# A change to a kernel

A Trainium2 kernel in raw Bass. Each change is traced through the code before it is run; then its result is given, and at the end why.

## The inputs

From the reference program:

~~~python
kernel_name = 'mk_macaron_d4_jaxref_r8_7e680e'
~~~

The reference program's inputs, by name, type and shape:

~~~text
L0_attn_x: float32 [4, 1024, 128]
L0_attn_Wq: float32 [128, 128]
L0_attn_Wk: float32 [128, 128]
L0_attn_Wv: float32 [128, 128]
L0_attn_Wfc: float32 [128, 128]
L0_ffn_router_w: float32 [8, 128]
L0_ffn_w1: float32 [8, 512, 128]
L0_ffn_b1: float32 [8, 512]
L0_ffn_w2: float32 [8, 128, 512]
L0_ffn_b2: float32 [8, 128]
L1_attn_w_qkv: float32 [128, 384]
L1_attn_w_out: float32 [128, 128]
L1_attn_b_out: float32 [128]
L1_ffn_w_gate: int32 [384, 128]
L1_ffn_w_up: int32 [384, 128]
L1_ffn_w_down: int32 [128, 384]
L2_attn_Wq: float32 [128, 128]
L2_attn_bq: float32 [128]
L2_attn_Wk: float32 [128, 128]
L2_attn_bk: float32 [128]
L2_attn_Wv: float32 [128, 128]
L2_attn_bv: float32 [128]
L2_attn_gamma: float32 []
L2_ffn_router_w: float32 [128, 8]
L2_ffn_router_b: float32 [8]
L2_ffn_w1: float32 [8, 128, 512]
L2_ffn_b1: float32 [8, 512]
L2_ffn_w2: float32 [8, 512, 128]
L2_ffn_b2: float32 [8, 128]
L3_attn_time_maa_x: float32 [128]
L3_attn_time_maa_w: float32 [128]
L3_attn_time_maa_k: float32 [128]
L3_attn_time_maa_v: float32 [128]
L3_attn_time_maa_r: float32 [128]
L3_attn_time_maa_g: float32 [128]
L3_attn_time_maa_w1: float32 [128, 160]
L3_attn_time_maa_w2: float32 [5, 32, 128]
L3_attn_time_decay: float32 [128]
L3_attn_time_decay_w1: float32 [128, 64]
L3_attn_time_decay_w2: float32 [64, 128]
L3_attn_time_faaaa: float32 [16, 8]
L3_attn_W_r: float32 [128, 128]
L3_attn_W_k: float32 [128, 128]
L3_attn_W_v: float32 [128, 128]
L3_attn_W_g: float32 [128, 128]
L3_attn_W_o: float32 [128, 128]
L3_attn_ln_gamma: float32 [128]
L3_attn_ln_beta: float32 [128]
L3_ffn_W_r: float32 [128, 128]
L3_ffn_W_k: float32 [128, 128]
L3_ffn_W_v: float32 [128, 128]
L3_ffn_mu_r: float32 [128]
L3_ffn_mu_k: float32 [128]
~~~

## The kernel

This version passes the check below. Parts that the changes do not touch are left out, as marked.

~~~python
from contextlib import ExitStack
import numpy as np
import concourse.bass as bass
import concourse.mybir as mybir
F32 = mybir.dt.float32
BF16 = mybir.dt.bfloat16
I32 = mybir.dt.int32
U32 = mybir.dt.uint32
ALU = mybir.AluOpType
ACT = mybir.ActivationFunctionType
AX = mybir.AxisListType
P = 128
B, S, D = 4, 1024, 128
T = B * S
CH = 512
# ... lines 16 to 92 left out
    n.banks = st.enter_context(nc.psum_tensor("bank", [P, 8, 512], F32))
    n.bank = [n.banks[:, i, :] for i in range(8)]
# ... lines 95 to 109 left out
class Norm:
    def __init__(self, nc, st, net, tag, dest, route, across=False, settled=False, joint=False, deep=False):
# ... lines 112 to 116 left out
        self.nc, self.net, self.dest, self.route = nc, net, dest, route
# ... lines 118 to 158 left out
    def view(self, t, c, width=D):
        if self.across:
            return t[:].rearrange("p (b n d) -> p b n d", b=B, d=width)[:, :, bass.ds(c, 1), :].rearrange(
# ... lines 162 to 167 left out
    def tile_at(self, c, i):
        return i * (NTT // B) + c if self.across else c * TPC + i
    def view3(self, t, c):
        if self.across:
            return t.rearrange("p (b n) r -> p b n r", b=B)[:, :, c, :]
# ... lines 173 to 293 left out
        nc, net = self.nc, self.net
# ... lines 295 to 394 left out
        nc, net = self.nc, self.net
# ... lines 396 to 456 left out
def every_sequence(body):
    for b in range(B):
# ... lines 459 to 746 left out
H = 16
HD = D // H
# ... lines 749 to 756 left out
    def __init__(self, nc, st, net, tag, dest, bank, across=False, bufs=3):
        self.nc, self.net, self.BUFS = nc, net, bufs
# ... lines 759 to 1064 left out
def swiglu_stage(nc, net, tag, src, dest, router, preload=(), after_experts=False):
# ... lines 1066 to 1245 left out
TPB = S // P
# ... lines 1247 to 1249 left out
NS = 6
KROWS = NS * HD
# ... lines 1252 to 1254 left out
LEAD = 2
# ... lines 1256 to 1259 left out
def slot(t, h, start, rows):
    at = (h // 2 % 2) * GROUP_ROWS + start
    return t[at:at + rows, (h // 4 * 2 + h % 2) % QRING, :]
NLOADS = len(Q_RUNS) + len(K_RUNS)
def load_head(net, sp, q_parts, k_parts, b, h):
    for parts, t, runs in ((q_parts, net.Q, Q_RUNS), (k_parts, net.K, K_RUNS)):
        for at, count, p, step in runs:
            rows = parts[p:p + (count if step else 1), h * HD:(h + 1) * HD, b * S:(b + 1) * S]
            sp.dma_start(slot(t, h, at * HD, count * HD),
                         rows if step else rows.broadcast_to([count, HD, S])).then_inc(net.heads_loaded[h % HRING], 16)
def rope_stage(nc, net, tag, src, q_parts, k_parts):
    with Scope(nc) as st:
# ... lines 1272 to 1288 left out
        def _(sp):
# ... lines 1290 to 1301 left out
            for hf in range(HPB):
                sp.wait_ge(stored[hf], 16 * 2 * NPART * B)
# ... lines 1304 to 1336 left out
        def _(pool):
            nc.gpsimd.memset(net.v1[:], 1.0).then_inc(set_up, 1)
            nc.gpsimd.memset(net.K[:], 1.0)
            nc.gpsimd.memset(net.Q[:], 0.0).then_inc(heads_clear, 1)
# ... lines 1341 to 1362 left out
def attention_stage(nc, net, tag, dest, q_parts, k_parts, router):
    with Scope(nc) as st:
# ... lines 1365 to 1368 left out
        PAIRS = TPB // 2
# ... lines 1370 to 1373 left out
        UNITS = B * H
        MCOLS = MROWS * TPB
# ... lines 1376 to 1378 left out
        nm = part.sb("nm", [P, NMRING, TPB])
        rem = part.sb("m_rem", [P, 2, TPB])
        mcols = part.sb("m_cols", [P, NMRING, MROWS, TPB], BF16)
        ident16 = part.sb("ident16", [P, P], BF16)
        mparts = part.sb("m_parts", [MCOLS, 2, P], BF16)
        rd = part.sb("rden", [P, 2, TPB, HEADS_SUMMED])
        vb = part.sb("vb", [P, H, TPB, VCOL])
        sums = part.sb("sums", [P, CH])
        pv_sel = part.sb("pv_sel", [P, HPB * SUM_COLS])
        o = part.sb("o", [P, 2, TPB, D])
# ... lines 1389 to 1392 left out
        (sel_loaded, v_clear, v_ready, a_ready, a_used, nm_split, split_step, s_ready, s_used, pv_step, sums_kept,
         over_step, y_added) = (part.sem(k) for k in (
             "sel_loaded", "v_clear", "v_ready", "a_ready", "a_used", "nm_split", "split_step", "s_ready", "s_used",
# ... lines 1396 to 1399 left out
        def a_bank(n):
            return net.banks[:, 2 * (n % 2):2 * (n % 2) + 2, :]
# ... lines 1402 to 1416 left out
        def ahead(b, h):
            if h < H:
                return b, h
            return None if is_last(b, B) else (b + 1, h - H)
        def before(b, h):
            if h > 0:
                return b, h - 1
            return None if is_first(b) else (b - 1, H - 1)
        def chunk(b, hf):
            return b * HPB + hf
        def p_at(b, h, kt):
            return ((b * H + h) * TPB + kt) % RING
        a_place, s_place = {}, {("max", 0, 0): 0}
        for v in range(LEAD):
            for qt in range(TPB):
                a_place["row", *divmod(v, H), qt] = len(a_place)
        for u in range(UNITS):
            b, h = divmod(u, H)
            for kt in range(TPB):
                if u + LEAD < UNITS:
                    a_place["row", *divmod(u + LEAD, H), kt] = len(a_place)
                for hf in range(HPB):
                    s_place["score", b, h, kt, hf] = len(s_place)
                if kt == TURN_AT and u + 1 < UNITS:
                    s_place["max", *divmod(u + 1, H)] = len(s_place)
                if kt == GATHER_AT and u > 0 and closes((u - 1) % H):
                    a_place["sums", *divmod(u - 1, H)] = len(a_place)
                if kt == END_AT and b > 0:
                    if h in (0, 1):
                        s_place["o", b - 1, h] = len(s_place)
                    if h in (2, 3):
                        a_place["y", b - 1, h - 2] = len(a_place)
                    if h in (5, 7):
                        s_place["xn", b - 1, h // 7] = len(s_place)
        a_place["sums", B - 1, H - 1] = len(a_place)
        for hf in range(HPB):
            s_place["o", B - 1, hf] = len(s_place)
        for hf in range(HPB):
            a_place["y", B - 1, hf] = len(a_place)
        for hf in range(HPB):
            s_place["xn", B - 1, hf] = len(s_place)
        @block.sync
        def _(sp):
            def rows(b, h):
                sp.wait_ge(s_used, s_place["max", b, h] + 1)
                for n in range(MROWS):
                    dst = slot(net.Q, h, KROWS + n, 1).rearrange("r (a t) -> r a t", t=P)
                    sp.dma_start(dst, mparts[n * TPB:(n + 1) * TPB, h % 2, :]).then_inc(m_rows[h % 2], 16)
            def body(b):
                for h in range(H):
                    rows(b, h)
                    fetched = ahead(b, h + HRING - 1)
                    if fetched:
                        last = before(b, h)
                        if last:
                            sp.wait_ge(s_ready, s_place["score", *last, TPB - 1, HPB - 1] + 1)
                        load_head(net, sp, q_parts, k_parts, *fetched)
            sp.dma_start(pv_sel[:], net.ins["pv_sel"]).then_inc(sel_loaded, 16)
            weights = expert_weights(net, "L2")
            for dst, w in weights:
                sp.dma_start(dst[:], w).then_inc(experts, 16)
            every_sequence(body)
            sp.wait_ge(experts, 16 * len(weights))
            for n in range(HRING):
                sp.wait_ge(loaded[n], 16 * NLOADS * B * H // HRING)
            for n in range(2):
                sp.wait_ge(m_rows[n], 16 * MROWS * B * H // 2)
        @block.tensor
        def _(pe):
            def take_a(n):
                need(pe, a_used, n - 1)
                return a_bank(n)
            def take_s(n):
                need(pe, s_used, n - 2)
                return s_bank(n)
            def big(b, h, qt, hf):
                if qt == 0 and hf == 0:
                    pe.wait_ge(loaded[h % HRING], (b * (H // HRING) + h // HRING + 1) * 16 * NLOADS)
                n = a_place["row", b, h, qt]
                out = take_a(n) if hf == 0 else a_bank(n)
                ins = nc.tensor.matmul(out[:, hf, :], slot(net.Q, h, 0, KROWS)[:, qt * P:(qt + 1) * P],
# ... lines 1498 to 1503 stand in the diff
                pe.wait_ge(nm_split, v + 1)
                nc.tensor.matmul(out[0:MCOLS, 0:P], mcols[:, v % NMRING].rearrange("p n q -> p (n q)"), ident16[:],
                                 start=True, stop=True).then_inc(s_ready, 1)
            def small(b, h, kt, hf):
                if kt == 0 and hf == 0:
                    pe.wait_ge(m_rows[h % 2], (b * (H // 2) + h // 2 + 1) * 16 * MROWS)
                out = take_s(s_place["score", b, h, kt, hf])
                nc.tensor.matmul(out[:], slot(net.K, h, 0, KROWS + MROWS)[:, kt * P:(kt + 1) * P],
                                 slot(net.Q, h, 0, KROWS + MROWS)[:, hf * CH:(hf + 1) * CH],
                                 start=True, stop=True).then_inc(s_ready, 1)
            def pv(row):
                unit, half = divmod(row, TPB)
                pair, half = divmod(half, 2)
                b, h = divmod(unit, H)
                if pair == 0 and half == 0:
                    pe.wait_ge(v_ready, unit + 1)
                    need(pe, sums_kept, closed(unit - 1))
                if half == 0:
                    pe.wait_ge(s_used, s_place["score", b, h, 2 * pair + 1, HPB - 1] + 1)
                cols = slice(half * CH // 2, (half + 1) * CH // 2)
                for odd in range(2):
                    kt = 2 * pair + odd
                    for hf in range(HPB):
                        at = (odd * HPB + hf) * VCOL
                        q = pT[:, p_at(b, h, kt), hf * CH:(hf + 1) * CH]
                        ins = nc.tensor.matmul(pv_bank[at:at + VCOL, cols], vb[:, h, kt, :], q[:, cols],
                                               start=(opens(h) and pair == 0 and half == 0), stop=(closes(h) and pair == PAIRS - 1),
                                               skip_group_check=True)
                if half == 1:
                    ins.then_inc(pv_step, 1)
            def gather(b, h):
                done = closed(b * H + h)
                if done == 1:
                    pe.wait_ge(sel_loaded, 16)
                pe.wait_ge(sums_kept, done)
                out = take_a(a_place["sums", b, h])
                W = HPB * SUM_COLS
                for i in range(TPC):
                    ins = nc.tensor.matmul(out[:, 0, i * W:(i + 1) * W], sums[:, i * P:(i + 1) * P],
                                           pv_sel[:], start=True, stop=True)
                ins.then_inc(a_ready, 1)
            def turn_o(b, hf):
                out = take_s(s_place["o", b, hf])
                pe.wait_ge(a_used, a_place["sums", b, H - 1] + 1)
                for i in range(TPC):
                    ins = nc.tensor.transpose(out[:, i * P:(i + 1) * P], o[:, b % 2, i * HPB + hf, :], net.ident[:])
                ins.then_inc(s_ready, 1)
            def project(b, hf):
                out = take_a(a_place["y", b, hf])
                pe.wait_ge(s_used, s_place["o", b, hf] + 1)
                for i in range(TPC):
                    t = slice(hf * CH + i * P, hf * CH + (i + 1) * P)
                    ins = nc.tensor.matmul(out[:, 0, i * P:(i + 1) * P], oT[:, t], net.L1_wout[:], start=True, stop=True)
                ins.then_inc(a_ready, 1)
            def turn_norm(b, hf):
                out = take_s(s_place["xn", b, hf])
                pe.wait_ge(norm.xn_ready, chunk(b, hf) + 1)
                rows = norm.turned_rows(chunk(b, hf))
                for i in range(TPC):
                    ins = nc.tensor.transpose(out[:, i * P:(i + 1) * P], rows[:, i, :], net.ident[:])
                ins.then_inc(s_ready, 1)
            def end_of_sequence(b, h):
                if h in (0, 1):
                    turn_o(b, h)
                if h in (2, 3):
                    project(b, h - 2)
                if h in (5, 7):
                    turn_norm(b, h // 7)
            def body(b):
                if is_first(b):
                    for h in range(LEAD):
                        for qt in range(TPB):
                            for hf in range(HPB):
                                big(b, h, qt, hf)
                            if h == 1 and qt == 3:
                                turn(b, 0)
                for h in range(H):
                    fetched, last, turned = ahead(b, h + LEAD), before(b, h), ahead(b, h + 1)
                    for kt in range(TPB):
# ... lines 1583 to 1588 stand in the diff
                        if (b * H + h) * TPB + kt >= PV_LAG:
                            pv((b * H + h) * TPB + kt - PV_LAG)
                        if kt == GATHER_AT and last and closes(last[1]):
                            gather(*last)
                        if kt == END_AT and not is_first(b):
                            end_of_sequence(b - 1, h)
            every_sequence(body)
            for row in range(UNITS * TPB - PV_LAG, UNITS * TPB):
                pv(row)
            gather(B - 1, H - 1)
            for h in range(H):
                end_of_sequence(B - 1, h)
        @block.scalar
        def _(act):
            def exp(b, h, kt):
                need(act, pv_step, ((b * H + h) * TPB + kt - RING) // 2 + 1)
                for hf in range(HPB):
                    n = s_place["score", b, h, kt, hf]
                    act.wait_ge(s_ready, n + 1)
                    nc.scalar.activation(pT[:, p_at(b, h, kt), hf * CH:(hf + 1) * CH], s_bank(n), ACT.Exp,
                                         scale=HD ** -0.5).then_inc(s_used, 1)
            def keep_max(b, h):
                n = s_place["max", b, h]
                need(act, m_rows[h % 2], (b * (H // 2) + h // 2) * 16 * MROWS)
                act.wait_ge(s_ready, n + 1)
                nc.scalar.activation(mparts[:, h % 2, :], s_bank(n)[0:MCOLS, 0:P], ACT.Copy).then_inc(s_used, 1)
            def evacuate(b, h):
                done = closed(b * H + h)
                act.wait_ge(pv_step, (b * H + h + 1) * PAIRS)
                if done > 1:
                    u = b * H + h - span(h)[2]
                    act.wait_ge(a_ready, a_place["sums", *divmod(u, H)] + 1)
                nc.scalar.activation(sums[:], pv_bank[:], ACT.Copy).then_inc(sums_kept, 1)
            def keep_o(b, hf):
                n = s_place["o", b, hf]
                if b > 0:
                    act.wait_ge(a_ready, a_place["y", b - 1, hf] + 1)
                act.wait_ge(s_ready, n + 1)
                nc.scalar.activation(oT[:, hf * CH:(hf + 1) * CH], s_bank(n), ACT.Copy).then_inc(s_used, 1)
            def keep_norm(b, hf):
                n = s_place["xn", b, hf]
                act.wait_ge(s_ready, n + 1)
                nc.scalar.activation(norm.view(dest, chunk(b, hf)), s_bank(n).rearrange("p (t d) -> p t d", d=D),
                                     ACT.Copy).then_inc(s_used, 1)
            def spread(b, hf, i):
                c = chunk(b, hf)
                if i == 0:
                    act.wait_ge(norm.shift_ready, c + 1)
                    if c > 0:
                        act.wait_ge(s_ready, s_place["xn", *divmod(c - 1, HPB)] + 1)
                rows, x = norm.turned_rows(c), norm.view(net.x, c)
                ins = nc.scalar.activation(rows[:, i, :], x[:, i, :], ACT.Identity, bias=norm.small(norm.shifts, c)[:, i:i + 1],
                                           scale=norm.rstd_at(c)[:, i:i + 1])
                if i == TPC - 1:
                    ins.then_inc(norm.xn_ready, 1)
            def end_of_sequence(b, h, kt):
                if kt == END_AT and h in (0, 1):
                    keep_o(b, h)
                if kt >= 4 and h in (4, 6):
                    spread(b, h // 6, kt - 4)
                if kt == END_AT and h in (5, 7):
                    keep_norm(b, h // 7)
            def body(b):
                if is_first(b):
                    keep_max(b, 0)
                for h in range(H):
                    last, turned = before(b, h), ahead(b, h + 1)
                    for kt in range(TPB):
                        exp(b, h, kt)
                        if kt == TURN_AT and turned:
                            keep_max(*turned)
                        if kt == PV_LAG - 1 and last and closes(last[1]):
                            evacuate(*last)
                        if not is_first(b):
                            end_of_sequence(b - 1, h, kt)
            every_sequence(body)
            evacuate(B - 1, H - 1)
            for h in range(H):
                for kt in range(TPB):
                    end_of_sequence(B - 1, h, kt)
        @block.gpsimd
        def _(pool):
            def split_max(b, h):
# ... lines 1672 to 1676 left out
                pool.wait_ge(a_used, a_place["row", b, h, TPB - 1] + 1)
# ... lines 1678 to 1684 left out
            def copy_v(b, h):
                need(pool, pv_step, ((b - 1) * H + h + 1) * PAIRS)
                nc.gpsimd.tensor_copy(vb[:, h, :, span(h)[1] * V1:(span(h)[1] + 1) * V1],
                                      net.v1[:, bass.ds(b * TPB, TPB), h * (HD + 1):(h + 1) * (HD + 1)]).then_inc(v_ready, 1)
# ... lines 1689 to 1693 left out
            def add_bias(b, hf):
# ... lines 1695 to 1697 left out
                pool.wait_ge(a_used, a_place["y", b, hf] + 1)
                nc.gpsimd.tensor_tensor(x3, x3, b_out, ALU.add).then_inc(norm.x_whole, 1)
            def body(b):
                if is_first(b):
# ... lines 1702 to 1704 left out
                    for h in range(LEAD):
                        copy_v(b, h)
                    split_max(b, 0)
                    for h in range(LEAD, AHEAD):
                        copy_v(b, h)
                    for h in range(1, LEAD - 1):
                        split_max(b, h)
                for h in range(H):
                    done, copied = ahead(b, h + LEAD - 1), ahead(b, h + AHEAD)
# ... lines 1714 to 1720 left out
            for h in range(H):
                end_of_sequence(B - 1, h)
        @block.vector
        def _(dve):
            def largest(b, h, qt):
                v, n = b * H + h, a_place["row", b, h, qt]
# ... lines 1727 to 1729 left out
                nc.vector.tensor_reduce(nm[:, v % NMRING, qt:qt + 1], a_bank(n).rearrange("p a t -> p (a t)"), AX.X, ALU.max,
                                        negate=True).then_inc(a_used, 1)
            def over(b, h):
                g, at, size = span(h)
                n = a_place["sums", b, h]
# ... lines 1735 to 1738 left out
                pv = a_bank(n)[:, 0, 0:TPC * HPB * SUM_COLS].rearrange(
# ... lines 1740 to 1744 left out
                nc.vector.tensor_tensor(o[:, b % 2, :, first:first + size * HD].rearrange("p t (s d) -> p t s d", d=HD),
                                        pv[:, :, :, 0:HD],
                                        bcast(rden.rearrange("p t (s a) -> p t s a", a=1), [P, TPB, size, HD]),
                                        ALU.mult).then_inc(a_used, 1)
            def end_of_sequence(b, h, qt):
                if qt == END_AT and h in (2, 3):
                    c, n = chunk(b, h - 2), a_place["y", b, h - 2]
                    x = net.x[:, bass.ds(c * CH, CH)]
                    dve.wait_ge(a_ready, n + 1)
                    nc.vector.tensor_tensor(x, x, a_bank(n)[:, 0, :], ALU.add).then_inc(a_used, 1)
# ... lines 1755 to 1760 left out
            def body(b):
                if is_first(b):
                    for h in range(LEAD):
                        for qt in range(TPB):
                            largest(b, h, qt)
                for h in range(H):
                    fetched, last = ahead(b, h + LEAD), before(b, h)
                    for qt in range(TPB):
# ... lines 1769 to 1775 left out
            over(B - 1, H - 1)
            for h in range(H):
                for qt in range(TPB):
                    end_of_sequence(B - 1, h, qt)
# ... lines 1780 to 1784 left out
        self.nc, self.net = nc, net
# ... lines 1786 to 1816 left out
def decay_stage(nc, net, tag, src, dest, router):
    with Scope(nc) as st:
# ... lines 1819 to 1822 left out
        qT, kT, qd, kd = (part.sb(k, [P, 2, B, P]) for k in ("qT", "kT", "qd", "kd"))
        kb, aT = part.sb("kb", [P, B, D]), part.sb("aT", [P, B, P])
        v1, state = part.sb("v1", [P, 2, B, W1]), part.sb("state", [P, 2, B, W1])
        den, rden, y = part.sb("den", [P, B]), part.sb("rden", [P, B]), part.sb("y", [P, B, D])
# ... lines 1827 to 1841 left out
        def _(pe):
# ... lines 1843 to 1847 left out
            def rows(n):
                need(pe, kv_biased, n)
                need(pe, carried, 2 * n)
                for b in range(B):
# ... lines 1852 to 1854 left out
            def scores(n):
                pe.wait_ge(qk_kept, 2 * (n + 1))
                need(pe, divided, 2 * n)
                for b in range(B):
# ... lines 1859 to 1861 left out
            def update(n):
                pe.wait_ge(weighted, n + 1)
                for b in range(B):
# ... lines 1865 to 1867 left out
            def sums(n):
# ... lines 1869 to 1871 left out
                for b in range(B):
# ... lines 1873 to 1882 left out
            for n in range(NCH):
                sums(n)
# ... lines 1885 to 1933 left out
        def _(dve):
            def weight(n):
# ... lines 1936 to 1947 left out
                nc.vector.tensor_tensor(qd[:, n % 2], qT[:, n % 2], bcast(q_power.rearrange("p (a t) -> p a t", a=1), [P, B, P]),
# ... lines 1949 to 1951 left out
            def decay(n):
                dve.wait_ge(a_ready, n + 1)
                nc.vector.tensor_tensor(aT[:], num_bank[0][:].rearrange("p (b t) -> p b t", b=B),
                                        bcast(w_decay.rearrange("p (a t) -> p a t", a=1), [P, B, P]),
# ... lines 1956 to 1963 left out
            def divide(n):
# ... lines 1965 to 1967 left out
                for m in range(2):
                    sums = num_bank[m][:, 0:2 * W1].rearrange("p (b e) -> p b e", b=2)
                    ins = nc.vector.tensor_scalar(den[:, 2 * m:2 * m + 2], sums[:, :, D], DEN_EPS, None, ALU.add)
# ... lines 1971 to 1974 left out
                for m in range(2):
                    sums = num_bank[m][:, 0:2 * W1].rearrange("p (b e) -> p b e", b=2)
                    steps.then(nc.vector.tensor_tensor(
                        pair(y, m), sums[:, :, 0:D],
# ... lines 1979 to 2009 left out
def rwkv_ffn_stage(nc, net, tag, src, dest, weights, out=None):
# ... lines 2011 to 2156 left out
NMIX = 5
# ... lines 2158 to 2162 left out
        self.net = net
# ... lines 2164 to 2180 left out
def time_mix_stage(nc, net, tag, src, dest, weights):
    with Scope(nc) as st:
        norm = Norm(nc, st, net, tag, dest, False)
        part = Part(nc, st, tag)
        W, K, V, R, G = range(NMIX)
# ... lines 2186 to 2193 left out
        S_t = part.sb("S", [P, HD, CH + 1])
# ... lines 2195 to 2213 left out
        MIX_BANK = {W: g_bank, K: k_bank, V: v_bank, R: r_bank, G: g_bank}
# ... lines 2215 to 2220 left out
        def _(pe):
# ... lines 2222 to 2228 left out
            def mix(c, f):
                pe.wait_ge(m_kept, 2 * c + (1 if f in (W, K) else 2))
# ... lines 2231 to 2282 left out
            for f in (W, K, V):
                mix(0, f)
            for c in range(NCH):
# ... lines 2286 to 2290 left out
                linear(c, "k", K, k_bank, k_ready)
# ... lines 2292 to 2300 left out
                for j in range(HD):
# ... lines 2302 to 2312 left out
                    if j == 4 and c + 1 < NCH:
                        mix(c + 1, W)
                        mix(c + 1, K)
# ... lines 2316 to 2406 left out
        def _(dve):
# ... lines 2408 to 2474 left out
            for c in range(NCH):
# ... lines 2476 to 2479 left out
                mix(c, K)
# ... lines 2481 to 2506 left out
def rotary_attention(nc, net, tag, src, dest, router):
    with Scope(nc) as st:
        part = Part(nc, st, tag)
        q_parts, k_parts = (nc.dram_tensor(f"{tag}_{w}_parts", [NPART, P, T], BF16, kind="Internal").ap() for w in "qk")
        net.heads_loaded = [part.sem(f"heads_loaded{n}") for n in range(HRING)]
        net.v1 = part.sb("v1", [P, T // P, H * (HD + 1)])
        net.Q, net.K = part.sb("Q", [P, QRING, S], BF16), part.sb("K", [P, QRING, S], BF16)
# ... lines 2514 to 2516 left out
    net.cos, net.sin = (st.enter_context(nc.sbuf_tensor(k, [P, S], F32)) for k in ("cos", "sin"))
# ... lines 2518 to 2520 left out
        net = open_net(nc, st, ins)
# ... lines 2522 to 2524 left out
        net.w1 = experts.enter_context(nc.sbuf_tensor("w1", [P, E, FF], F32))
        net.bs = experts.enter_context(nc.sbuf_tensor("bs", [P, E, BCOLS], F32))
        net.w2 = experts.enter_context(nc.sbuf_tensor("w2", [P, E, FC, D], F32))
# ... lines 2528 to 2627 left out
def kernel(**inputs):
# ... lines 2629 to 2638 left out
    return r.results[0]["out_x"].reshape(B, S, D)
~~~

## The check

Each version is built for the chip and then run in the instruction-level simulator with its race detector on. The run must end, and the outputs must be finite and agree with the reference within bounds. A version can fail by a data race, a semaphore race, a deadlock, NaN or inf, wrong values, a read of memory that it has not written, or a refusal by the build. The simulator fills memory that was never written with NaN and refuses most reads of bytes that still belong to an earlier tile.

## Change 1, to the kernel above

~~~diff
--- before.py
+++ after.py
@@ -1498,6 +1498,12 @@
                                        slot(net.K, h, 0, KROWS)[:, hf * CH:(hf + 1) * CH], start=True, stop=True)
                 if hf == HPB - 1:
                     ins.then_inc(a_ready, 1)
+            def keep_busy(h, kt, hf):
+                if h == H - LEAD and kt == 0 and hf == 0:
+                    pe.wait_ge(a_used, a_place["row", B - 1, H - 1, TPB - 1] + 1)
+                other = H - LEAD + (h + 1) % LEAD
+                nc.tensor.matmul(a_bank(kt)[:, hf, :], slot(net.Q, other, 0, KROWS)[:, kt * P:(kt + 1) * P],
+                                 slot(net.K, other, 0, KROWS)[:, hf * CH:(hf + 1) * CH], start=True, stop=True)
             def turn(b, h):
                 v = b * H + h
                 out = take_s(s_place["max", b, h])
@@ -1583,6 +1589,8 @@
                         for hf in range(HPB):
                             if fetched:
                                 big(*fetched, kt, hf)
+                            else:
+                                keep_busy(h, kt, hf)
                             small(b, h, kt, hf)
                         if kt == TURN_AT and turned:
                             turn(*turned)
~~~

### Trace

1. Hunk 1 adds `keep_busy(h, kt, hf)`: one conditional PE wait on `a_used`, then a matmul into `a_bank(kt)[:, hf, :]` (banks 0-1 for even kt, 2-3 for odd), reading K and Q slots of head `other`, with no increment. Hunk 2 calls it in an `else`, before `small`, when `fetched` is None.

2. When does the branch run? `ahead(b, h + LEAD)` is None only for the last sequence with h + 2 >= 16, so at b = 3, h = 14 and 15. The first call is (14, 0, 0), the last (15, 7, 1): 32 matmuls. `other` is 14 + 15 % 2 = 15 at h = 14, and 14 + 16 % 2 = 14 at h = 15.

3. Are the operands written and stable? `big(3, 14, ...)` and `big(3, 15, ...)` ran at h = 12 and 13 after waiting on `loaded`, and read the same rows 0:KROWS. SP's `load_head` needs `ahead(b, h + HRING - 1)`, and no head beyond (3, 15) exists to replace these slots. The m rows that SP still writes start at KROWS = 6 * 8 = 48, outside rows 0:48. The reads close.

4. Legality: the shape is `big`'s own, a [P, 512] F32 output in one bank with bf16 operands and `start=True`. Each matmul fills one 2 KiB bank, the limit the Trainium skill's PSUM page gives. No semaphore count moves, since there is no increment.

5. Could the new wait hang? With sums groups of three heads (VCOL allows at most 32 partitions in four blocks, so 3 * 9 columns fit), place of row (3, 15, 7) is 511 other rows + 18 sums of b 0-2 + 4 sums of b = 3 + 6 y = 539. The wait asks for `a_used` >= 540. All 512 row matmuls are already issued by h = 13, and `largest` on DVE needs their completion. It is met.

6. What does that wait order? Every DVE `largest` read and every earlier `over` and y read has finished, so banks 0-3 are free at h = 14, kt = 0. The matmuls at h = 14 have no reader pending.

7. Is a new reader created later, while `keep_busy` still runs? `gather(*last)` runs at kt == GATHER_AT when the preceding head closes a group. With three per group, head 14 closes one, so at h = 15 gather (3, 14) takes place 540, an even number: `a_bank(540)` is banks 0-1, half 0. It increments `a_ready`, and DVE's `over` reads `a_bank(n)[:, 0, ...]` and only then increments `a_used` to 541.

8. After that gather, PE goes to kt = GATHER_AT + 1 and calls `keep_busy(15, kt, hf)`. Its wait fires only at h = 14, kt = 0, and asks for 540, not 541. An even kt writes bank 0. Does another wait order it behind `over`? `small` waits through `take_s` on `s_used`, raised by ACT in `exp`; `turn` does not run at h = 15, as `turned` is None; `pv` waits on `v_ready`, `sums_kept` and `s_used`. ACT's `evacuate(3, 15)` comes after the loop. Nothing leads from `over` to this matmul.

9. The values of GATHER_AT, PV_LAG and END_AT, and `closes`, are left out. Bounds: the gather follows `evacuate` at kt = PV_LAG - 1, and `turn_o` at END_AT <= 7 waits for the last `over`, so it follows the gather. If GATHER_AT is 5 or less, kt = 6 writes bank 0 under the read. If it is 6, kt = 7 writes only banks 2-3 and the collision disappears. If instead head 13 closes a group, the gather comes at h = 14 and all of h = 15 follows it, still with no wait.

10. Afterwards: gather (3, 15) at place 541 waits for `a_used` 540, and `project` waits through `take_a`; PE writes are in issue order, as the skill's PSUM page says. These close.

11. Forecast: operands, counts and the wait are sound. The weak place is the sums bank: its reader on DVE has no order against the later `keep_busy` writes at h = 15, which is a race and a bank conflict for most placements of GATHER_AT. It escapes only by parity if the gather sits at kt = 6 or later.

Verdict before the run: it fails with a data race (chance of passing: 32 in 100).

### Result

The version failed with a data race.

~~~text
PsumBankConflict: PSUM bank conflict (core 0): DVE READ(bank) and the earlier PE WRITE(bank) both use PSUM bank 0, partitions 0-31, and nothing orders them: the earlier instruction is PE instruction #6663 and engine DVE is only synchronized with PE instructions through #6654.
Prior Instruction I-25540 :  PE Matmult out=[dt.float32@bank_set:[[4096, 128], [1, 512]]] in=[dt.bfloat16@attn1_K_set+265216:[[4096, 48], [1, 512]], dt.bfloat16@attn1_Q_set+265984:[[4096, 48], [1, 128]]] start_tensor_calc=True stop_tensor_calc=True tile_size=(64, 128) tile_position=(64, 0) 
Current Instruction I-30747 : DVE Reciprocal wait:S[attn1_a_ready]>=541 out=[dt.float32@attn1_rden_set:[[48, 128], [3, 8], [1, 2]]] in=[dt.float32@bank_set+8:[[4096, 128], [27, 8], [9, 2]]]  update:S[attn1_over_step]++1
~~~

## Trying a fix

Steps 8 and 9 found this, in step 9's head-13 variant. Offsets 265216 and 265984 decode to `other` 15, kt 6: `keep_busy(14, 6, 0)` overwrites bank 0, and nothing orders it against `over` (`a_ready` 541, place 540), which reads it. Half 1 has no remaining reader, so the filler belongs there.

~~~diff
--- before.py
+++ after.py
@@ -1503,5 +1503,5 @@
                     pe.wait_ge(a_used, a_place["row", B - 1, H - 1, TPB - 1] + 1)
                 other = H - LEAD + (h + 1) % LEAD
-                nc.tensor.matmul(a_bank(kt)[:, hf, :], slot(net.Q, other, 0, KROWS)[:, kt * P:(kt + 1) * P],
+                nc.tensor.matmul(a_bank(kt)[:, HPB - 1, :], slot(net.Q, other, 0, KROWS)[:, kt * P:(kt + 1) * P],
                                  slot(net.K, other, 0, KROWS)[:, hf * CH:(hf + 1) * CH], start=True, stop=True)
             def turn(b, h):
~~~

All 32 filler matmuls now write banks 1 or 3. `gather`, `over`, `project` and the y addition use half 0 only, and the first call's wait covers every `largest` read of half 1. No count, wait or allocation changes, and heads 14 and 15 share one row tile. The remaining risk is a left-out reader of half 1 or another hidden fault in the unordered filler; neither looks likely. Chance of passing: 88 in 100.

The patched version passed the check.

The run confirms that moving the filler to half 1 removes the conflict and exposes no other fault; the patched version was not run on a chip. It cures the fault without a new wait and keeps all 32 matmuls. It gives up the filler's use of half 0: both `hf` passes now write the same bank. That no left-out line reads half 1 during the filler was assumed; the check reported no unordered access there.

## Why change 1 failed

The deciding rule is on the Trainium skill's PSUM page: a TensorE write and a VectorE read of one bank and quadrant must be kept apart. Before the change, `big` took banks through `take_a`, which waits for their last user's release, and between the last rows and the last gather only the gather of head 13 wrote one of them, also through `take_a`. On a chip an overlap in time raises `PSUM_COLLISION` and can give wrong reads, and a write that lands after the gather but before the read destroys the sums.

The trace in hindsight. The forecast of a data race was right. Step 8 decided it: no wait leads from `over` of place 540 to the later bank-0 writes.

Step 7, "head 14 closes one, so at h = 15 gather (3, 14) takes place 540", is false: the conflicting write uses head 15 as `other`, which happens only at h = 14, and it follows that gather. Head 13 closes the group. Step 6, "The matmuls at h = 14 have no reader pending", fails for those issued after the gather that write bank 0.

Step 11, "It escapes only by parity", is false: with the gather at h = 14, (15, 0, 0) writes bank 0 after it at any GATHER_AT, with no wait on `over`. Step 8's "calls `keep_busy(15, kt, hf)`" carries step 7's error, since the calls behind that gather begin at h = 14. There `turn(3, 15)` does run, but the `split_max` behind its `nm_split` wait asks for `a_used` 540 in the printed lines, which again does not cover `over` of place 540.

Step 5's 539 and 540 hold. Its groups of three heads do not hold throughout: the reported read has `[9, 2]`, two heads. Its "512 row matmuls" are 512 row places, with two matmuls each. Steps 5, 7 and 9 guessed at the left-out `closes`; step 9 did name the head-13 case, which the result settles.

To carry over. When filler matmuls write into a ping-pong PSUM pair behind one wait, list every later user of those banks inside the filler's range, here the gathered sums, and check that its reader's release is also waited for, or write the filler to a bank with no such reader.
